# A change to a kernel

A Trainium2 kernel in raw Bass. Each change is traced through the code before it is run; then its result is given, and at the end why.

## The inputs

From the reference program:

~~~python
kernel_name = 'mk_gnn_resnorm_d4_gnn_r8_2b8d7e'
~~~

The reference program's inputs, by name, type and shape:

~~~text
x: float32 [6250, 64]
src: int32 [206250]
dst: int32 [206250]
edge_type_32: int32 [206250]
edge_weight1: float32 [206250, 1]
L0_gnn_weight: float32 [32, 64, 64]
L0_gnn_E_per_rel: int32 [32]
L1_gnn_Ws: float32 [3, 64, 64]
L1_gnn_bs: float32 [3, 64]
L1_gnn_W_out: float32 [64, 64]
L1_gnn_b_out: float32 [64]
L2_gnn_W1: float32 [128, 129]
L2_gnn_b1: float32 [128]
L2_gnn_W2: float32 [64, 128]
L2_gnn_b2: float32 [64]
L2_gnn_W_ih: float32 [192, 64]
L2_gnn_b_ih: float32 [192]
L2_gnn_W_hh: float32 [192, 64]
L2_gnn_b_hh: float32 [192]
L3_gnn_weight: float32 [64, 64]
L3_gnn_bias: float32 [64]
~~~

## The kernel

This version passes the check below. Parts that the changes do not touch are left out, as marked.

~~~python
import concourse.bass as bass
import numpy as np
from concourse import mybir
from concourse.alu_op_type import AluOpType as ALU
# ... lines 5 to 10 stand in the diff
N = 6250
E = 206250
D = 64
HID = 128
R = 32
NB = (N + P - 1) // P
NP = NB * P
ET = (E + P - 1) // P
HALF = 13
RING = 2 * HALF
ITER = ET // RING
# ... lines 22 to 29 stand in the diff
        return ctx.enter_context(nc.sbuf_tensor(name, shape, dt))
    m.src = sb("src", [P, ET], I32)
    m.dst = sb("dst", [P, ET], I32)
    m.rel = sb("rel", [P, ET], I32)
# ... lines 34 to 58 stand in the diff
    m.bout = sb("bout", [P, D])
    m.wa = sb("wa", [D, HID])
    m.wb = sb("wb", [D, HID])
    m.wc = sb("wc", [P, HID])
    m.bh = sb("bh", [P, HID])
    m.w2 = sb("w2", [HID, D])
    m.b2 = sb("b2", [P, D])
    m.wih = sb("wih", [D, 3 * D])
    m.whh = sb("whh", [D, 3 * D])
    m.bih = sb("bih", [P, 3 * D])
    m.bhh = sb("bhh", [P, 3 * D])
    m.w3 = sb("w3", [D, D])
    m.b3 = sb("b3", [P, D])
# ... lines 72 to 81 stand in the diff
    return m
def load(nc, m, a):
    with nc.semaphore("loaded") as loaded, nc.semaphore("iotas") as iotas, nc.semaphore("ready") as ready, \
# ... lines 85 to 91 stand in the diff
        @block.sync
        def _(sp):
            for t, name in plain:
                sp.dma_start(t[:], a[name]).then_inc(loaded, 16)
            sp.dma_start(m.x[:], a["x"].rearrange("(b p) d -> p b d", p=P)).then_inc(loaded, 16)
            for t, name in row_bias:
                sp.dma_start(t[:], a[name].partition_broadcast(P)).then_inc(loaded, 16)
            sp.dma_start(m.b1[:], a["b1"].partition_broadcast(P)).then_inc(loaded, 16)
        @block.gpsimd
        def _(pool):
            pool.iota(m.iota[:], [[1, P]], base=0, channel_multiplier=0,
                      allow_small_or_imprecise_dtypes=True).then_inc(iotas, 1)
            pool.iota(m.iota_p[:], [[1, 1]], base=0, channel_multiplier=1,
                      allow_small_or_imprecise_dtypes=True).then_inc(iotas, 1)
            pool.memset(m.ident[:], 0.0).then_inc(ident_zero, 1)
            pool.wait_ge(ident_zero, 1)
            pool.affine_select(out=m.ident[:], in_=m.ident[:], compare_op=ALU.not_equal, fill=1.0, base=0,
                               pattern=[[-1, P]], channel_multiplier=1).then_inc(iotas, 1)
        @block.tensor
        def _(pe):
            pe.wait_ge(ready, 3)
            for c in range(4):
                w = ET // 4
                nc.tensor.matmul(m.ps[:, c, 0:w], m.ones[:], m.tmp[0:1, :, :].rearrange("p b d -> p (b d)")[:, c * w:(c + 1) * w],
                                 start=True, stop=True).then_inc(based, 1)
# ... lines 117 to 123 stand in the diff
            dve.tensor_copy(m.local[:], m.dst[:]).then_inc(ready, 1)
            dve.wait_ge(ready, 3)
            dve.wait_ge(based, 4)
            w = ET // 4
            for c in range(4):
                dve.tensor_tensor(m.local[:, c * w:(c + 1) * w], m.local[:, c * w:(c + 1) * w], m.ps[:, c, 0:w],
                                  ALU.subtract)
# ... lines 131 to 140 stand in the diff
        t = table.rearrange("(n r) d -> n (r d)", r=R)
# ... lines 142 to 154 stand in the diff
            if b >= 2:
                e.wait_ge(stored[b % 2], 16 * (b // 2))
            o = y[:, b % 2, lo * half:(lo + 1) * half]
            i = m.ps[:, 4 * (b % 2) + 2 * lo:4 * (b % 2) + 2 * lo + 2, :].rearrange("p q c -> p (q c)")
            (e.copy(o, i) if lo else e.tensor_copy(o, i)).then_inc(copied, 1)
        @block.vector
        def _(dve):
            for b in range(NB):
                copy(dve, b, dve_copied, 0)
        @block.scalar
        def _(act):
            for b in range(NB):
# ... lines 167 to 172 stand in the diff
                sp.dma_start(t[b * P:(b + 1) * P, :], y[:, b % 2, :]).then_inc(stored[b % 2], 16)
            for i in range(2):
                sp.wait_ge(stored[i], 16 * ((NB + 1 - i) // 2))
def window_starts(nc, m, engine, i, u):
    if u % HALF == 0:
        _, m.starts = nc.values_load_multi_w_load_instructions(
# ... lines 179 to 262 stand in the diff
        window_q = flat[:, 0:HALF, :]
        turned_hot = other[:, 0:2, :]
        act_in = other[:, 2:4, :]
        act_out = other[:, 4:6, :]
        block = ctx.enter_context(nc.Block())
        def wait(e, sem, count, so_far=0):
            if not isinstance(count, int) or count > 0:
                e.wait_ge(sem, so_far + count)
        @block.scalar
        def _(act):
            def stage(i, h):
                act.copy(m.stage[:, h * HALF:(h + 1) * HALF],
                         m.src[:, bass.ds(i * RING + h * HALF, HALF)]).then_inc(staged, 1)
            def turn(i, u):
                g = i * RING + u
                act.wait_ge(spread, g + 1)
                wait(act, hidden, g - 1)
                act.copy(turned_hot[:, u % 2, :], m.ps[:, 2 + u % 2, 0:P]).then_inc(turned, 1)
            def relu(i, u):
                g = i * RING + u
                act.wait_ge(hidden, g + 1)
                wait(act, summed, g - 1, tiles0)
                act.activation(act_out[:, u % 2, :], m.ps[:, 4 + u % 2, 0:HID], ACT.Relu).then_inc(activated, 1)
# ... lines 286 to 303 left out
        def _(pool):
            def gather(i):
# ... lines 306 to 316 left out
        def _(sp):
            def fetch(i):
                for u in range(RING):
                    g = i * RING + u
                    base = window_starts(nc, m, sp, i, u)
# ... lines 322 to 327 left out
        def _(pe):
# ... lines 329 to 342 left out
            def total(i, u):
                g = i * RING + u
                wait(pe, added, g - 1, tiles0)
                pe.wait_ge(activated, g + 1)
                nc.tensor.matmul(m.ps[:, u % 2, 0:P], act_out[:, u % 2, :], m.onehot[:, u, :], start=True,
                                 stop=True).then_inc(summed, 1)
# ... lines 349 to 363 left out
        def _(dve):
            def compare(i, u):
                dve.tensor_scalar(m.onehot[:, u, :], m.iota[:], m.local[:, bass.ds(i * RING + u, 1)], None,
                                  ALU.is_equal).then_inc(compared, 1)
            def bias(i, u):
                g = i * RING + u
                dve.wait_ge(landed[u % RING], 16 * iters0 + 16 * i + 16 * (u // RING) + 16)
                wait(dve, hidden, g - 1)
                dve.scalar_tensor_tensor(act_in[:, u % 2, :], m.wc[:], m.attr[:, bass.ds(g, 1)],
                                         m.feat[:, u % RING, :], op0=ALU.mult, op1=ALU.add).then_inc(biased, 1)
            def add(i, u):
                g = i * RING + u
                base = window_starts(nc, m, dve, i, u)
                dve.wait_ge(summed, tiles0 + g + 1)
                wait(dve, added, g, tiles0)
                window = m.acc[:, bass.ds(base, P)]
                dve.tensor_tensor(window, window, m.ps[:, u % 2, 0:P], ALU.add).then_inc(added, 1)
            def steps(i, last):
                for u in range(RING):
                    if not last or u + 2 < RING:
                        bias(i, u + 2)
                    add(i, u)
                    if not last:
                        compare(i + 1, u)
            dve.memset(m.acc[:], 0.0).then_inc(cleared, 1)
            for u in range(RING):
# ... lines 390 to 396 stand in the diff
            steps(ITER - 1, True)
def products(nc, m, name, width, per_bank, operands, dest):
    groups = [range(g, min(g + per_bank, NB)) for g in range(0, NB, per_bank)]
    multiplied, copied = m.multiplied, m.copied
# ... lines 401 to 403 left out
    with nc.Block() as block:
        @block.tensor
        def _(pe):
            for g, blocks in enumerate(groups):
                if g >= 8:
                    pe.wait_ge(copied[g % 2], copies0[g % 2] + (g - 8) // 2 + 1)
                for j, b in enumerate(blocks):
                    pairs = operands(b)
                    for k, (w, x) in enumerate(pairs):
                        last = nc.tensor.matmul(m.ps[0:w.shape[1], g % 8, j * width:(j + 1) * width], w, x,
                                                start=k == 0, stop=k == len(pairs) - 1)
                last.then_inc(multiplied, 1)
        def copy(e, g, put):
            blocks = groups[g]
            e.wait_ge(multiplied, groups0 + g + 1)
            rows = operands(0)[0][0].shape[1]
            put(dest(blocks[0], len(blocks)), m.ps[0:rows, g % 8, 0:len(blocks) * width]).then_inc(copied[g % 2], 1)
        @block.vector
        def _(dve):
            for g in range(0, len(groups), 2):
                copy(dve, g, dve.tensor_copy)
        @block.scalar
        def _(act):
            for g in range(1, len(groups), 2):
                copy(act, g, act.copy)
def transpose_rows(nc, m, rows, out=None):
# ... lines 430 to 442 left out
def per_feature(t, width=D):
    return t.unsqueeze(1).broadcast_to([P, NB, width])
def layer_norm(nc, m, update, out_dram=None):
    total, mean, rstd = m.st
    with nc.semaphore("step") as step, nc.semaphore("stored") as stored, nc.Block() as block:
        @block.vector
        def _(dve):
# ... lines 450 to 465 left out
        def _(act):
            act.wait_ge(step, 4)
            act.activation(m.tmp[:], m.x[:], ACT.Square).then_inc(step, 1)
            act.wait_ge(step, 7)
            act.activation(mean[:], total[:], ACT.Sqrt).then_inc(step, 1)
        if out_dram is not None:
            @block.sync
            def _(sp):
                sp.wait_ge(step, 10)
                full = N // P
                sp.dma_start(out_dram[0:full * P, :].rearrange("(b p) d -> p b d", p=P),
                             m.x[:, 0:full, :]).then_inc(stored, 16)
                sp.dma_start(out_dram[full * P:N, :], m.x[0:N - full * P, full, :]).then_inc(stored, 16)
                sp.wait_ge(stored, 32)
def degrees(nc, m):
    with nc.semaphore("step") as step, nc.Block() as block:
        @block.vector
        def _(dve):
# ... lines 484 to 493 left out
        def _(act):
            act.wait_ge(step, 3)
            act.activation(m.st[2][:], m.st[0][:], ACT.Sqrt).then_inc(step, 1)
            act.activation(m.dinv3[:], m.st[1][:], ACT.Sqrt).then_inc(step, 1)
def scale_and_store(nc, m, rows, scale, table, bias=None, width=D):
    with nc.semaphore("scaled") as scaled, nc.semaphore("stored") as stored, nc.Block() as block:
        @block.vector
        def _(dve):
            if scale is not None:
                dve.tensor_tensor(rows, rows, per_node(scale), ALU.mult).then_inc(scaled, 1)
            if bias is not None:
                dve.tensor_tensor(rows, rows, per_feature(bias, width), ALU.add).then_inc(scaled, 1)
        @block.sync
        def _(sp):
            if scale is not None or bias is not None:
                sp.wait_ge(scaled, 1)
            sp.dma_start(table[0:NP, :].rearrange("(b p) d -> p b d", p=P), rows).then_inc(stored, 16)
            sp.wait_ge(stored, 16)
def gcn_finish(nc, m, bias):
    r = m.rows[:, :, 0:D]
    with nc.semaphore("step") as step, nc.Block() as block:
        @block.vector
        def _(dve):
            dve.tensor_tensor(m.cur[:], r, m.h[:], ALU.add).then_inc(step, 1)
            dve.wait_ge(step, 1)
            dve.tensor_tensor(m.cur[:], m.cur[:], per_node(m.dinv1), ALU.mult).then_inc(step, 1)
            dve.wait_ge(step, 2)
            dve.tensor_tensor(m.cur[:], m.cur[:], per_feature(bias), ALU.add).then_inc(step, 1)
            dve.wait_ge(step, 3)
            dve.tensor_scalar(m.cur[:], m.cur[:], 0.0, None, ALU.max)
def add_bias(nc, m, rows, bias, scale=None, by_degree=False):
    with nc.semaphore("step") as step, nc.Block() as block:
        @block.vector
        def _(dve):
# ... lines 528 to 536 left out
def gru(nc, m, aggrT):
    r, z, n = m.h, m.tmp, m.rows
    rz = lambda lo: (m.bih[:, lo:lo + D], m.bhh[:, lo:lo + D])
    for lo, out in ((0, r), (D, z)):
# ... lines 541 to 548 left out
    with nc.semaphore("step") as step, nc.Block() as block:
        @block.vector
        def _(dve):
            at = 0
            for lo, g in ((0, r), (D, z)):
                for b in rz(lo):
                    if at:
                        dve.wait_ge(step, at)
                    dve.tensor_tensor(g[:], g[:], per_feature(b), ALU.add).then_inc(step, 1)
                    at += 1
            for part, b in ((i_n, m.bih), (h_n, m.bhh)):
                dve.tensor_tensor(part, part, per_feature(b[:, 2 * D:3 * D]), ALU.add).then_inc(step, 1)
            dve.wait_ge(step, 8)
            dve.tensor_tensor(h_n, h_n, r[:], ALU.mult).then_inc(step, 1)
            dve.wait_ge(step, 9)
            dve.tensor_tensor(h_n, h_n, i_n, ALU.add).then_inc(step, 1)
            dve.wait_ge(step, 11)
            dve.tensor_tensor(m.cur[:], m.x[:], h_n, ALU.subtract).then_inc(step, 1)
            dve.wait_ge(step, 12)
            dve.tensor_tensor(m.cur[:], m.cur[:], z[:], ALU.mult).then_inc(step, 1)
# ... lines 569 to 571 left out
        def _(act):
            act.wait_ge(step, 6)
            act.activation(r[:], r[:], ACT.Sigmoid).then_inc(step, 1)
            act.activation(z[:], z[:], ACT.Sigmoid).then_inc(step, 1)
            act.wait_ge(step, 10)
            act.activation(h_n, h_n, ACT.Tanh).then_inc(step, 1)
def build(nc, a, out):
# ... lines 579 to 589 stand in the diff
        layer_norm(nc, m, m.rows[:, :, 0:D])
        for i in range(3):
# ... lines 592 to 598 stand in the diff
        project(nc, m, m.wout[:], m.h, D)
        add_bias(nc, m, m.h[:], m.bout[:])
        layer_norm(nc, m, m.h[:])
        transpose_rows(nc, m, m.x)
        project(nc, m, m.wa[:], m.rows, HID)
        scale_and_store(nc, m, m.rows[:], None, p_table)
        project(nc, m, m.wb[:], m.rows, HID)
        scale_and_store(nc, m, m.rows[:], None, q_table, bias=m.bh[:], width=HID)
        with nc.semaphore("padded") as padded, nc.Block() as block:
            @block.sync
            def _(sp):
                sp.dma_start(q_table[NP:NP + P, :], m.ident[:]).then_inc(padded, 16)
                sp.wait_ge(padded, 16)
        edge_mlp_sum(nc, m, p_table, q_table)
        sums_to_rows(nc, m, HID, m.w2[:], m.cur, D)
        add_bias(nc, m, m.cur[:], m.b2[:], by_degree=True)
        transpose_rows(nc, m, m.cur, m.acc[0:D, 0:NP])
        gru(nc, m, m.acc[0:D, 0:NP])
        layer_norm(nc, m, m.cur[:])
# ... lines 618 to 624 stand in the diff
def kernel(**inputs):
    import numpy as _np
    import concourse.bacc as _bacc
    from concourse import mybir as _mybir
    from concourse.bass_utils import run_bass_kernel_spmd as _run
# ... lines 630 to 639 left out
        "attr": by_tile(v["edge_weight1"]), "w0": v["L0_gnn_weight"].transpose(1, 0, 2).reshape(D, R * D),
# ... lines 641 to 656 left out
~~~

## The check

Each version is built for the chip and then run in the instruction-level simulator with its race detector on. The run must end, and the outputs must be finite and agree with the reference within bounds. A version can fail by a data race, a semaphore race, a deadlock, NaN or inf, wrong values, a read of memory that it has not written, or a refusal by the build. The simulator fills memory that was never written with NaN and refuses most reads of bytes that still belong to an earlier tile.

## Change 1, to the kernel above

~~~diff
--- before.py
+++ after.py
@@ -5,6 +5,8 @@
 from contextlib import ExitStack
 F32 = mybir.dt.float32
 I32 = mybir.dt.int32
+F16 = mybir.dt.float16
+BF16 = mybir.dt.bfloat16
 ACT = mybir.ActivationFunctionType
 AX = mybir.AxisListType
 P = 128
@@ -22,8 +24,31 @@
 assert ITER * RING == ET
 EPS = 1e-5
 BANK = 512
+WIN = 8
+WT = 4
+NW = NP // WIN
+KEYS = WIN * NB
+CHUNK = BANK
+NC = (NP + CHUNK - 1) // CHUNK
+TAIL = NP - (NC - 1) * CHUNK
+PIECE = 7
+NPIECE = NB // PIECE
+GROUP = 8
+assert NPIECE * PIECE == NB and NW * WIN == NP and WT * P * 4 <= 2048
 class Mem:
     pass
+def edge_semaphores(sem, name):
+    s = Mem()
+    s.landed = [sem(f"{name}landed{u}") for u in range(RING)]
+    s.staged = sem(name + "staged")
+    s.compared, s.summed, s.added = sem(name + "compared"), sem(name + "summed"), sem(name + "added")
+    s.cleared = sem(name + "cleared")
+    s.passes = 0
+    return s
+def edge_buffers(flat):
+    feat = flat[:, 0:RING * HID].rearrange("p (u d) -> p u d", u=RING)
+    onehot = flat[:, RING * HID:RING * (HID + P)].rearrange("p (u d) -> p u d", u=RING)
+    return feat, onehot, flat[:, RING * (HID + P):RING * (HID + P + 1)].bitcast(I32)
 def alloc(nc, ctx):
     m = Mem()
     def sb(name, shape, dt=F32):
@@ -34,25 +59,39 @@
     m.src_rel = sb("src_rel", [P, ET], I32)
     m.attr = sb("attr", [P, ET])
     m.local = sb("local", [P, ET])
-    m.stage = sb("stage", [P, RING], I32)
-    m.feat = sb("feat", [P, RING, HID])
-    m.onehot = sb("onehot", [P, RING, P])
-    m.acc = sb("acc", [P, NP + P])
-    m.xT = sb("xT", [D, NP])
     m.x = sb("x", [P, NB, D])
-    m.cur = sb("cur", [P, NB, D])
-    m.h = sb("h", [P, NB, D])
-    m.rows = sb("rows", [P, NB, HID])
-    m.tmp = sb("tmp", [P, NB, D])
+    store = sb("store", [P, RING * (HID + P + 1)])
+    m.feat, m.onehot, m.stage = edge_buffers(store)
+    m.sums = store[:, 0:4 * CHUNK].rearrange("p (k a n) -> p k a n", k=2, a=2)
+    m.keys = store[:, 0:2 * WT * KEYS].bitcast(F16).rearrange("p (k j n) -> p k j n", k=4, j=WT)
+    at = 2 * WT * KEYS
+    m.los = store[:, at:at + 2 * WT * P].bitcast(BF16).rearrange("p (k j n) -> p k j n", k=4, j=WT)
+    m.bases = store[:, at + 2 * WT * P:at + 2 * WT * P + NW]
+    m.arena = sb("arena", [P, NP + P + NP + NB * (HID + 3 * D)])
+    at = 0
+    def take(columns, d=None, rows=P):
+        nonlocal at
+        at += columns
+        flat = m.arena[0:rows, at - columns:at]
+        return flat if d is None else flat.rearrange("p (b d) -> p b d", d=d)
+    m.acc = take(NP + P)
+    m.h = take(NB * D, D)
+    m.xT = take(NP, rows=D)
+    m.parts = m.arena[:, at - NP:at].bitcast(BF16)[:, 0:NB * 3 * D].rearrange("p (b d) -> p b d", d=3 * D)
+    m.wide = m.arena[:, at:at + NB * (HID + 2 * D)]
+    m.rows = take(NB * HID, HID)
+    m.tmp = take(NB * D, D)
+    m.cur = take(NB * D, D)
     m.deg = sb("deg", [P, NB])
     m.dinv1 = sb("dinv1", [P, NB])
     m.dinv3 = sb("dinv3", [P, NB])
     m.st = [sb(f"st{i}", [P, NB]) for i in range(3)]
     m.ident = sb("ident", [P, P])
+    m.twice = sb("twice", [P, D])
+    m.fast = sb("fast", [1, 1], I32)
     m.iota = sb("iota", [P, P])
     m.iota_p = sb("iota_p", [P, 1])
     m.ones = sb("ones", [1, P])
-    m.w0 = sb("w0", [D, R * D])
     m.w1 = sb("w1", [D, 3, D])
     m.wout = sb("wout", [D, D])
     m.b1 = sb("b1", [P, 3, D])
@@ -72,10 +111,13 @@
     m.ps = ctx.enter_context(nc.psum_tensor("ps", [P, 8, BANK], F32))
     def sem(name):
         return ctx.enter_context(nc.semaphore(name))
-    m.landed = [sem(f"landed{u}") for u in range(RING)]
-    m.staged = sem("staged")
-    m.compared, m.summed, m.added = sem("compared"), sem("summed"), sem("added")
-    m.passes = 0
+    m.always = edge_semaphores(sem, "")
+    m.general = edge_semaphores(sem, "general_")
+    m.arrived = [sem(f"arrived{j}") for j in range(NPIECE)]
+    m.piece_used = sem("piece_used")
+    m.left_a, m.left_b = sem("left_a"), sem("left_b")
+    m.joined, m.chunk_out = sem("joined"), sem("chunk_out")
+    m.dense_passes = 0
     m.multiplied = sem("multiplied")
     m.copied = [sem("dve_copied"), sem("act_copied")]
     m.groups, m.copies = 0, [0, 0]
@@ -85,7 +127,7 @@
             nc.semaphore("based") as based, nc.semaphore("ident_zero") as ident_zero, nc.Block() as block:
         row_bias = [(m.bout, "bout"), (m.bh, "bh"), (m.b2, "b2"), (m.bih, "bih"), (m.bhh, "bhh"), (m.b3, "b3"),
                     (m.wc, "wc")]
-        plain = [(m.src, "src"), (m.dst, "dst"), (m.rel, "rel"), (m.attr, "attr"), (m.xT, "xT"), (m.w0, "w0"),
+        plain = [(m.src, "src"), (m.dst, "dst"), (m.rel, "rel"), (m.attr, "attr"),
                  (m.w1, "w1"), (m.wout, "wout"), (m.wa, "wa"), (m.wb, "wb"), (m.w2, "w2"), (m.wih, "wih"),
                  (m.whh, "whh"), (m.w3, "w3")]
         total = 16 * (len(row_bias) + len(plain) + 2)
@@ -117,7 +159,6 @@
         @block.vector
         def _(dve):
             dve.memset(m.ones[:], 1.0).then_inc(ready, 1)
-            dve.memset(m.feat[:], 1.0)
             dve.wait_ge(loaded, total)
             dve.tensor_copy(m.tmp[0:1, :, :].rearrange("p b d -> p (b d)")[:, 0:ET], m.dst[0:1, :]).then_inc(ready, 1)
             dve.scalar_tensor_tensor(m.src_rel[:], m.src[:], float(R), m.rel[:], op0=ALU.mult, op1=ALU.add)
@@ -131,10 +172,13 @@
         @block.scalar
         def _(act):
             act.wait_ge(iotas, 3)
+            act.copy(m.twice[0:D, :], m.ident[0:D, 0:D])
+            act.copy(m.twice[D:P, :], m.ident[D:P, D:P])
             act.wait_ge(loaded, total)
-def relation_table(nc, m, table):
+def relation_table(nc, m, weights, xT, table):
     y = m.rows[:, 0:2 * R * D // HID, :].rearrange("p b d -> p (b d)").rearrange("p (k c) -> p k c", k=2)
-    with nc.semaphore("rel_multiplied") as multiplied, \
+    with nc.sbuf_tensor("w0", [D, R * D], F32) as w0, nc.semaphore("w0_loaded") as w0_loaded, \
+            nc.semaphore("rel_multiplied") as multiplied, \
             nc.semaphore("rel_act_copied") as act_copied, nc.semaphore("rel_dve_copied") as dve_copied, \
             nc.semaphore("stored0") as stored0, nc.semaphore("stored1") as stored1, nc.Block() as block:
         stored = [stored0, stored1]
@@ -142,13 +186,14 @@
         half = R * D // 2
         @block.tensor
         def _(pe):
+            pe.wait_ge(w0_loaded, 32)
             for b in range(NB):
                 if b >= 2:
                     pe.wait_ge(act_copied, b - 1)
                     pe.wait_ge(dve_copied, b - 1)
                 for q in range(4):
                     k = nc.tensor.matmul(m.ps[:, 4 * (b % 2) + q, :], m.xT[:, b * P:(b + 1) * P],
-                                         m.w0[:, q * BANK:(q + 1) * BANK], start=True, stop=True)
+                                         w0[:, q * BANK:(q + 1) * BANK], start=True, stop=True)
                 k.then_inc(multiplied, 1)
         def copy(e, b, copied, lo):
             e.wait_ge(multiplied, b + 1)
@@ -167,6 +212,8 @@
                 copy(act, b, act_copied, 1)
         @block.sync
         def _(sp):
+            sp.dma_start(w0[:], weights).then_inc(w0_loaded, 16)
+            sp.dma_start(m.xT[:], xT).then_inc(w0_loaded, 16)
             for b in range(NB):
                 sp.wait_ge(act_copied, b + 1)
                 sp.wait_ge(dve_copied, b + 1)
@@ -179,84 +226,394 @@
             m.dst[0:1, bass.ds(i * RING + u, HALF)], engines=(engine.engine,), min_val=0, max_val=N - 1,
             skip_runtime_bounds_check_because="a destination is one of the N nodes")
     return m.starts[u % HALF]
+def edge_sum_programs(nc, m, s, table, index, width, rows):
+    landed, staged, compared, summed, added, cleared = s.landed, s.staged, s.compared, s.summed, s.added, s.cleared
+    tiles0, iters0 = s.passes * ET, s.passes * ITER
+    clears0 = s.passes
+    s.passes += 1
+    def scalar(act):
+        def stage(i, first):
+            for h in range(2):
+                if not first:
+                    act.wait_ge(summed, tiles0 + RING * (i - 1) + HALF * (h + 1))
+                act.copy(m.stage[:, h * HALF:(h + 1) * HALF],
+                         index[:, bass.ds(i * RING + h * HALF, HALF)]).then_inc(staged, 1)
+        stage(0, True)
+        with act.Fori(1, ITER) as i:
+            stage(i, False)
+    def gpsimd(pool):
+        def gather(i):
+            for u in range(RING):
+                if u % HALF == 0:
+                    pool.wait_ge(staged, 2 * iters0 + 2 * i + u // HALF + 1)
+                    pool.nop(nofuse=True)
+                pool.indirect_dma_start(m.feat[:, u, 0:width], None, table,
+                                        bass.IndirectOffsetOnAxis(ap=m.stage[:, u:u + 1], axis=0)
+                                        ).then_inc(landed[u], 16)
+        gather(0)
+        with pool.Fori(1, ITER) as i:
+            gather(i)
+    def tensor(pe):
+        def tiles(i, first):
+            for u in range(RING):
+                pe.wait_ge(landed[u], 16 * iters0 + 16 * i + 16)
+                pe.wait_ge(compared, tiles0 + RING * i + u + 1)
+                if not (first and u < 2):
+                    pe.wait_ge(added, tiles0 + RING * i + u - 1)
+                nc.tensor.matmul(m.ps[0:rows, u % 2, 0:P], m.feat[:, u, 0:rows], m.onehot[:, u, :],
+                                 start=True, stop=True).then_inc(summed, 1)
+        if rows > width:
+            pe.wait_ge(cleared, 2)
+        tiles(0, True)
+        with pe.Fori(1, ITER) as i:
+            tiles(i, False)
+    def vector(dve):
+        def compare(i, u):
+            dve.tensor_scalar(m.onehot[:, u, :], m.iota[:], m.local[:, bass.ds(i * RING + u, 1)], None,
+                              ALU.is_equal).then_inc(compared, 1)
+        def add(i, u, first):
+            base = window_starts(nc, m, dve, i, u)
+            dve.wait_ge(summed, tiles0 + RING * i + u + 1)
+            if not (first and u == 0):
+                dve.wait_ge(added, tiles0 + RING * i + u)
+            window = m.acc[0:rows, bass.ds(base, P)]
+            dve.tensor_tensor(window, window, m.ps[0:rows, u % 2, 0:P], ALU.add).then_inc(added, 1)
+        dve.memset(m.acc[0:rows, :], 0.0).then_inc(cleared, 1)
+        if rows > width:
+            dve.memset(m.feat[:, :, width:rows], 1.0).then_inc(cleared, 1)
+        for u in range(RING):
+            compare(0, u)
+        dve.wait_ge(cleared, clears0 + 1)
+        def tiles(i, first):
+            for u in range(RING):
+                add(i, u, first)
+                compare(i + 1, u)
+        tiles(0, True)
+        with dve.Fori(1, ITER - 1) as i:
+            tiles(i, False)
+        for u in range(RING):
+            add(ITER - 1, u, False)
+    return {"scalar": scalar, "gpsimd": gpsimd, "tensor": tensor, "vector": vector}
 def edge_sum(nc, m, table, index, width, rows):
     with ExitStack() as ctx:
-        cleared = ctx.enter_context(nc.semaphore("cleared"))
-        landed, staged, compared, summed, added = m.landed, m.staged, m.compared, m.summed, m.added
-        tiles0, iters0 = m.passes * ET, m.passes * ITER
-        m.passes += 1
+        programs = edge_sum_programs(nc, m, m.always, table, index, width, rows)
         block = ctx.enter_context(nc.Block())
+        block.scalar(programs["scalar"])
+        block.gpsimd(programs["gpsimd"])
+        block.tensor(programs["tensor"])
+        block.vector(programs["vector"])
+def adjacency(nc, m, counts, starts_dram):
+    with ExitStack() as ctx:
+        def sb(name, shape, dt=F32):
+            return ctx.enter_context(nc.sbuf_tensor(name, shape, dt))
+        def sem(name):
+            return ctx.enter_context(nc.semaphore(name))
+        above = NB * CHUNK
+        key = m.arena[:, above:above + ET]
+        lo = m.arena[:, above + ET:above + 2 * ET]
+        pick = sb("pick", [P, GROUP, WT])
+        picked = sem("picked")
+        firsts = m.rows[:].rearrange("p b d -> p (b d)")[:, 0:ET]
+        passed = m.rows[:].rearrange("p b d -> p (b d)")[:, ET:2 * ET]
+        part = m.rows[:].rearrange("p b d -> p (b d)")[:, 2 * ET:3 * ET].bitcast(I32)
+        cols = (NW + P - 1) // P
+        edge_of = sb("edge_of", [P, 2, cols])
+        before = sb("before", [P, 2, cols])
+        start = sb("start", [P, cols])
+        start_i = sb("start_i", [P, cols], I32)
+        wide = sb("wide", [P, cols])
+        wides = sb("wides", [P, 1])
+        ones = sb("ones_col", [P, 1])
+        starts = sb("starts", [1, cols * P], I32)
+        base = m.bases
+        key_iota = sb("key_iota", [P, KEYS], F16)
+        lo_iota = sb("lo_iota", [P, P], BF16)
+        keys = m.keys
+        los = m.los
+        out = m.arena[:, 0:NB * CHUNK].bitcast(F16).rearrange("p (k h n) -> p k h n", k=2, h=NB)
+        iotas, step, moved, summed_wide = sem("iotas"), sem("step"), sem("moved"), sem("summed_wide")
+        keyed, lowed, counted, kept = sem("keyed"), sem("lowed"), sem("counted"), sem("kept")
+        stored = [sem("chunk_stored0"), sem("chunk_stored1")]
+        block = ctx.enter_context(nc.Block())
+        def windows(c, group):
+            n = (CHUNK if c < NC - 1 else TAIL) // WIN // GROUP
+            return n, (1 if c == 0 else 0)
+        def window_tiles(engine, c, i):
+            _, regs = nc.values_load_multi_w_load_instructions(
+                starts[0:1, bass.ds(c * (CHUNK // WIN) + i * GROUP, GROUP)], engines=(engine.engine,), min_val=0,
+                max_val=ET - WT, skip_runtime_bounds_check_because="clipped to that where it is computed")
+            return regs
+        @block.gpsimd
+        def _(pool):
+            pool.iota(key_iota[:].rearrange("p (h n) -> p h n", n=WIN), [[1, NB], [NB, WIN]], base=0,
+                      channel_multiplier=0, allow_small_or_imprecise_dtypes=True).then_inc(iotas, 1)
+            pool.iota(lo_iota[:], [[1, P]], base=0, channel_multiplier=0,
+                      allow_small_or_imprecise_dtypes=True).then_inc(iotas, 1)
+            pool.iota(base[:], [[KEYS, NW]], base=0, channel_multiplier=0,
+                      allow_small_or_imprecise_dtypes=True).then_inc(iotas, 1)
+            for k in range(2):
+                pool.iota(edge_of[:, k, :], [[WIN, cols]], base=k * WIN, channel_multiplier=cols * WIN,
+                          allow_small_or_imprecise_dtypes=True).then_inc(iotas, 1)
+            pool.wait_ge(iotas, 5)
+            def low(c, i, first):
+                for u in range(GROUP):
+                    w = c * (CHUNK // WIN) + i * GROUP + u
+                    pool.wait_ge(picked, w + 1)
+                    pool.nop(nofuse=True)
+                    if not (first and u < 4):
+                        pool.wait_ge(counted, w - 3)
+                        pool.nop(nofuse=True)
+                    for j in range(WT):
+                        last = pool.tensor_scalar(los[:, u % 4, j, :], lo_iota[:], pick[:, u, j:j + 1], None,
+                                                  ALU.is_equal)
+                    last.then_inc(lowed, 1)
+            for c in range(NC):
+                n, peeled = windows(c, 0)
+                if peeled:
+                    low(c, 0, True)
+                with pool.Fori(peeled, n) as i:
+                    low(c, i, False)
+        @block.vector
+        def _(dve):
+            dve.tensor_scalar(part, m.src[:], 7, None, ALU.arith_shift_right).then_inc(step, 1)
+            dve.wait_ge(step, 1)
+            dve.tensor_copy(passed, part).then_inc(step, 1)
+            dve.tensor_copy(key, m.dst[:]).then_inc(step, 1)
+            dve.wait_ge(step, 3)
+            dve.scalar_tensor_tensor(key, key, float(NB), passed, op0=ALU.mult, op1=ALU.add)
+            dve.scalar_tensor_tensor(lo, passed, -float(P), m.src[:], op0=ALU.mult, op1=ALU.add).then_inc(step, 1)
+            dve.tensor_tensor(firsts, m.dst[:], m.local[:], ALU.subtract).then_inc(step, 1)
+            dve.memset(ones[:], 1.0)
+            dve.wait_ge(iotas, 5)
+            at = 5
+            for k in range(2):
+                for j in range(cols):
+                    dve.wait_ge(step, at)
+                    dve.tensor_scalar(passed, firsts, edge_of[:, k, j:j + 1], 0.0, ALU.is_lt, ALU.add,
+                                      accum_out=before[:, k, j:j + 1]).then_inc(step, 1)
+                    at += 1
+            dve.wait_ge(step, at)
+            dve.tensor_scalar(start[:], before[:, 0, :], -1.0, 0.0, ALU.add, ALU.max).then_inc(step, 1)
+            dve.wait_ge(step, at + 1)
+            dve.tensor_scalar(start[:], start[:], float(ET - WT), None, ALU.min).then_inc(step, 1)
+            dve.wait_ge(step, at + 2)
+            dve.tensor_copy(start_i[:], start[:]).then_inc(step, 1)
+            dve.tensor_tensor(wide[:], before[:, 1, :], start[:], ALU.subtract).then_inc(step, 1)
+            dve.wait_ge(step, at + 4)
+            dve.tensor_scalar(wide[:], wide[:], float(WT), None, ALU.is_gt).then_inc(step, 1)
+            dve.wait_ge(step, at + 5)
+            dve.tensor_reduce(wides[:], wide[:], axis=AX.X, op=ALU.add).then_inc(step, 1)
+            dve.wait_ge(summed_wide, 1)
+            dve.tensor_scalar(m.fast[:], m.ps[0:1, 0, 0:1], 0.5, None, ALU.is_lt).then_inc(step, 1)
+            dve.wait_ge(moved, 32)
+            dve.wait_ge(step, at + 7)
+            def compare(c, i, first):
+                tiles = window_tiles(dve, c, i)
+                for u in range(GROUP):
+                    w = c * (CHUNK // WIN) + i * GROUP + u
+                    if not (first and u < 4):
+                        dve.wait_ge(counted, w - 3)
+                    for j in range(WT):
+                        last = dve.tensor_scalar(keys[:, u % 4, j, :], key_iota[:], base[:, bass.ds(w, 1)],
+                                                 key[:, bass.ds(tiles[u] + j, 1)], ALU.add, ALU.is_equal)
+                    last.then_inc(keyed, 1)
+            for c in range(NC):
+                n, peeled = windows(c, 0)
+                if peeled:
+                    compare(c, 0, True)
+                with dve.Fori(peeled, n) as i:
+                    compare(c, i, False)
+        @block.tensor
+        def _(pe):
+            at = 5 + 2 * cols
+            pe.wait_ge(step, at + 6)
+            nc.tensor.matmul(m.ps[0:1, 0, 0:1], wides[:], ones[:], start=True, stop=True).then_inc(summed_wide, 1)
+            pe.wait_ge(step, at + 7)
+            def count(c, i, first):
+                for u in range(GROUP):
+                    w = c * (CHUNK // WIN) + i * GROUP + u
+                    pe.wait_ge(keyed, w + 1)
+                    pe.wait_ge(lowed, w + 1)
+                    if not first:
+                        pe.wait_ge(kept, w - 7)
+                    for j in range(WT):
+                        last = nc.tensor.matmul(m.ps[:, u, 0:KEYS], los[:, u % 4, j, :], keys[:, u % 4, j, :],
+                                                start=j == 0, stop=j == WT - 1)
+                    last.then_inc(counted, 1)
+            for c in range(NC):
+                n, peeled = windows(c, 0)
+                if peeled:
+                    count(c, 0, True)
+                with pe.Fori(peeled, n) as i:
+                    count(c, i, False)
         @block.scalar
         def _(act):
-            def stage(i, first):
-                for h in range(2):
+            act.wait_ge(moved, 32)
+            act.wait_ge(step, 5)
+            def choose(c, i, first):
+                tiles = window_tiles(act, c, i)
+                for u in range(GROUP):
                     if not first:
-                        act.wait_ge(summed, tiles0 + RING * (i - 1) + HALF * (h + 1))
-                    act.copy(m.stage[:, h * HALF:(h + 1) * HALF],
-                             index[:, bass.ds(i * RING + h * HALF, HALF)]).then_inc(staged, 1)
-            stage(0, True)
-            with act.Fori(1, ITER) as i:
-                stage(i, False)
+                        act.wait_ge(lowed, c * (CHUNK // WIN) + (i - 1) * GROUP + u + 1)
+                    act.copy(pick[:, u, :], lo[:, bass.ds(tiles[u], WT)]).then_inc(picked, 1)
+            def keep(c, i):
+                for u in range(GROUP):
+                    w = c * (CHUNK // WIN) + i * GROUP + u
+                    act.wait_ge(counted, w + 1)
+                    act.copy(out[:, c % 2, :, bass.ds(i * (GROUP * WIN) + u * WIN, WIN)],
+                             m.ps[:, u, 0:KEYS].rearrange("p (h n) -> p h n", n=WIN)).then_inc(kept, 1)
+            for c in range(NC):
+                if c >= 2:
+                    act.wait_ge(stored[c % 2], 16 * NPIECE * (c // 2))
+                n, peeled = windows(c, 0)
+                if peeled:
+                    choose(c, 0, True)
+                    keep(c, 0)
+                with act.Fori(peeled, n) as i:
+                    choose(c, i, False)
+                    keep(c, i)
+        @block.sync
+        def _(sp):
+            sp.wait_ge(step, 5 + 2 * cols + 3)
+            sp.dma_start(starts_dram.rearrange("(p k) -> p k", p=P), start_i[:]).then_inc(moved, 16)
+            sp.wait_ge(moved, 16)
+            sp.dma_start(starts[:], starts_dram.rearrange("(a w) -> a w", a=1)).then_inc(moved, 16)
+            for c in range(NC):
+                n = CHUNK if c < NC - 1 else TAIL
+                sp.wait_ge(kept, c * (CHUNK // WIN) + n // WIN)
+                for j in range(NPIECE):
+                    sp.dma_start(counts[c, j].rearrange("p (h n) -> p h n", n=CHUNK)[:, :, 0:n],
+                                 out[:, c % 2, j * PIECE:(j + 1) * PIECE, 0:n]).then_inc(stored[c % 2], 16)
+            for k in range(2):
+                sp.wait_ge(stored[k], 16 * NPIECE * ((NC + 1 - k) // 2))
+def dense_sum_programs(nc, m, counts, parts, ring, sums):
+    passes = m.dense_passes
+    m.dense_passes += 1
+    chunks0, pieces0 = passes * NC, passes * NC * NPIECE
+    arrived, used, left_a, left_b, joined, chunk_out = m.arrived, m.piece_used, m.left_a, m.left_b, m.joined, m.chunk_out
+    def wait(e, sem, count, so_far):
+        if not isinstance(count, int) or count > 0:
+            e.wait_ge(sem, so_far + count)
+    def chunks(e, program):
+        program(0, 0, CHUNK)
+        program(1, 1, CHUNK)
+        with e.Fori(1, (NC - 1) // 2) as i:
+            for k in range(2):
+                program(2 * i + k, k, CHUNK)
+        program(NC - 1, (NC - 1) % 2, TAIL)
+    def sync(sp):
+        def load(c, k, n):
+            for j in range(NPIECE):
+                wait(sp, used, NPIECE * (c - 1) + j + 1, pieces0)
+                piece = counts[bass.ds(c, 1), j].rearrange("a p (h n) -> p (a h) n", n=CHUNK)
+                sp.dma_start(ring[:, j, :, 0:n], piece[:, :, 0:n]).then_inc(arrived[j], 16)
+        chunks(sp, load)
+    def tensor(pe):
+        def join(c, k, n):
+            pe.wait_ge(left_a, chunks0 + c + 1)
+            pe.wait_ge(left_b, chunks0 + c + 1)
+            wait(pe, chunk_out, c - 1, chunks0)
+            nc.tensor.matmul(m.ps[0:D, 4 + k, 0:n], m.twice[:], sums[:, k, 0, 0:n], start=True, stop=False)
+            nc.tensor.matmul(m.ps[0:D, 4 + k, 0:n], m.ident[0:D, 0:D], sums[0:D, k, 1, 0:n], start=False,
+                             stop=True).then_inc(joined, 1)
+        def multiply(c, k, n):
+            wait(pe, left_a, c - 1, chunks0)
+            wait(pe, left_b, c - 1, chunks0)
+            for j in range(NPIECE):
+                pe.wait_ge(arrived[j], 16 * chunks0 + 16 * c + 16)
+                for h in range(PIECE):
+                    b = j * PIECE + h
+                    nc.tensor.matmul(m.ps[:, k, 0:n], parts[:, b, 0:2 * D], ring[:, j, h, 0:n], start=b == 0,
+                                     stop=b == NB - 1)
+                    last = nc.tensor.matmul(m.ps[0:D, 2 + k, 0:n], parts[:, b, 2 * D:3 * D], ring[:, j, h, 0:n],
+                                            start=b == 0, stop=b == NB - 1)
+                last.then_inc(used, 1)
+            if not isinstance(c, int) or c > 0:
+                join(c - 1, 1 - k, CHUNK)
+        chunks(pe, multiply)
+        join(NC - 1, (NC - 1) % 2, TAIL)
+    def scalar(act):
+        def leave(c, k, n):
+            act.wait_ge(used, pieces0 + NPIECE * (c + 1))
+            wait(act, joined, c - 1, chunks0)
+            act.copy(sums[:, k, 0, 0:n], m.ps[:, k, 0:n]).then_inc(left_a, 1)
+        chunks(act, leave)
+    def vector(dve):
+        def put(c, k, n):
+            dve.wait_ge(joined, chunks0 + c + 1)
+            dve.tensor_copy(m.acc[0:D, bass.ds(c * CHUNK, n)], m.ps[0:D, 4 + k, 0:n]).then_inc(chunk_out, 1)
+        def leave(c, k, n):
+            dve.wait_ge(used, pieces0 + NPIECE * (c + 1))
+            wait(dve, joined, c - 1, chunks0)
+            dve.tensor_copy(sums[0:D, k, 1, 0:n], m.ps[0:D, 2 + k, 0:n]).then_inc(left_b, 1)
+            if not isinstance(c, int) or c > 0:
+                put(c - 1, 1 - k, CHUNK)
+        chunks(dve, leave)
+        put(NC - 1, (NC - 1) % 2, TAIL)
+    return {"sync": sync, "tensor": tensor, "scalar": scalar, "vector": vector}
+def split(nc, m, rows, parts):
+    with nc.semaphore("step") as step, nc.Block() as block:
+        @block.vector
+        def _(dve):
+            rest, left = m.tmp[:], rows
+            at = 0
+            for k in range(3):
+                dve.tensor_copy(parts[:, :, k * D:(k + 1) * D], left).then_inc(step, 1)
+                at += 1
+                dve.wait_ge(step, at)
+                if k < 2:
+                    dve.tensor_tensor(rest, left, parts[:, :, k * D:(k + 1) * D], ALU.subtract).then_inc(step, 1)
+                    at += 1
+                    dve.wait_ge(step, at)
+                    left = rest
+def neighbour_sum(nc, m, rows, table, counts):
+    with ExitStack() as ctx:
+        parts = m.parts
+        split(nc, m, rows, parts)
+        ring = m.wide.bitcast(F16).rearrange("p (j h n) -> p j h n", j=NPIECE, h=PIECE)
+        sums = m.sums
+        dense = dense_sum_programs(nc, m, counts, parts, ring, sums)
+        gather = edge_sum_programs(nc, m, m.general, table, m.src, D, D)
+        block = ctx.enter_context(nc.Block())
+        def either(engine, name):
+            fast = nc.values_load(m.fast[:], engines=(engine.engine,), min_val=0, max_val=1,
+                                  skip_runtime_bounds_check_because="the result of a comparison")
+            with engine.If(fast == 1):
+                if name in dense:
+                    dense[name](engine)
+                else:
+                    engine.nop()
+            with engine.Else():
+                if name in gather:
+                    gather[name](engine)
+                else:
+                    engine.nop()
+        @block.sync
+        def _(sp):
+            either(sp, "sync")
         @block.gpsimd
         def _(pool):
-            def gather(i):
-                for u in range(RING):
-                    if u % HALF == 0:
-                        pool.wait_ge(staged, 2 * iters0 + 2 * i + u // HALF + 1)
-                        pool.nop(nofuse=True)
-                    pool.indirect_dma_start(m.feat[:, u, 0:width], None, table,
-                                            bass.IndirectOffsetOnAxis(ap=m.stage[:, u:u + 1], axis=0)
-                                            ).then_inc(landed[u], 16)
-            gather(0)
-            with pool.Fori(1, ITER) as i:
-                gather(i)
+            either(pool, "gpsimd")
         @block.tensor
         def _(pe):
-            def tiles(i, first):
-                for u in range(RING):
-                    pe.wait_ge(landed[u], 16 * iters0 + 16 * i + 16)
-                    pe.wait_ge(compared, tiles0 + RING * i + u + 1)
-                    if not (first and u < 2):
-                        pe.wait_ge(added, tiles0 + RING * i + u - 1)
-                    nc.tensor.matmul(m.ps[0:rows, u % 2, 0:P], m.feat[:, u, 0:rows], m.onehot[:, u, :],
-                                     start=True, stop=True).then_inc(summed, 1)
-            tiles(0, True)
-            with pe.Fori(1, ITER) as i:
-                tiles(i, False)
-        @block.vector
-        def _(dve):
-            def compare(i, u):
-                dve.tensor_scalar(m.onehot[:, u, :], m.iota[:], m.local[:, bass.ds(i * RING + u, 1)], None,
-                                  ALU.is_equal).then_inc(compared, 1)
-            def add(i, u, first):
-                base = window_starts(nc, m, dve, i, u)
-                dve.wait_ge(summed, tiles0 + RING * i + u + 1)
-                if not (first and u == 0):
-                    dve.wait_ge(added, tiles0 + RING * i + u)
-                window = m.acc[0:rows, bass.ds(base, P)]
-                dve.tensor_tensor(window, window, m.ps[0:rows, u % 2, 0:P], ALU.add).then_inc(added, 1)
-            dve.memset(m.acc[0:rows, :], 0.0).then_inc(cleared, 1)
-            for u in range(RING):
-                compare(0, u)
-            dve.wait_ge(cleared, 1)
-            def tiles(i, first):
-                for u in range(RING):
-                    add(i, u, first)
-                    compare(i + 1, u)
-            tiles(0, True)
-            with dve.Fori(1, ITER - 1) as i:
-                tiles(i, False)
-            for u in range(RING):
-                add(ITER - 1, u, False)
+            either(pe, "tensor")
+        @block.scalar
+        def _(act):
+            either(act, "scalar")
+        @block.vector
+        def _(dve):
+            either(dve, "vector")
 def edge_mlp_sum(nc, m, table, q):
     with ExitStack() as ctx:
         sem = lambda name: ctx.enter_context(nc.semaphore(name))
-        landed, staged, compared, summed, added = m.landed, m.staged, m.compared, m.summed, m.added
-        tiles0, iters0 = m.passes * ET, m.passes * ITER
-        m.passes += 1
+        s = m.always
+        landed, staged, compared, summed, added, cleared = s.landed, s.staged, s.compared, s.summed, s.added, s.cleared
+        tiles0, iters0 = s.passes * ET, s.passes * ITER
+        clears0 = s.passes + 1
+        s.passes += 1
         fetched = [sem(f"fetched{u}") for u in range(HALF)]
-        names = ("cleared", "spread", "turned", "hidden", "biased", "activated")
-        cleared, spread, turned, hidden, biased, activated = map(sem, names)
+        names = ("spread", "turned", "hidden", "biased", "activated")
+        spread, turned, hidden, biased, activated = map(sem, names)
         flat = m.h[:].rearrange("p b d -> p (b d)").rearrange("p (k c) -> p k c", c=HID) if NB % 2 == 0 else \
             m.h[:, 0:NB - 1, :].rearrange("p (k two) d -> p k (two d)", two=2)
         other = m.tmp[:, 0:NB - 1, :].rearrange("p (k two) d -> p k (two d)", two=2)
@@ -390,7 +747,7 @@
                 compare(0, u)
             bias(0, 0)
             bias(0, 1)
-            dve.wait_ge(cleared, 1)
+            dve.wait_ge(cleared, clears0 + 1)
             steps(0, False)
             with dve.Fori(1, ITER - 1) as i:
                 steps(i, False)
@@ -579,11 +936,14 @@
     rel_table = nc.dram_tensor("rel_table", (NP * R, D), F32).ap()
     h_table = nc.dram_tensor("h_table", (NP, D), F32).ap()
     p_table = nc.dram_tensor("p_table", (NP, HID), F32).ap()
+    counts = nc.dram_tensor("counts", (NC, NPIECE, P, PIECE * CHUNK), F16).ap()
+    starts = nc.dram_tensor("window_starts", ((NW + P - 1) // P * P,), I32).ap()
     q_table = nc.dram_tensor("q_table", (NP + P, HID), F32).ap()
     with ExitStack() as ctx:
         m = alloc(nc, ctx)
         load(nc, m, a)
-        relation_table(nc, m, rel_table)
+        adjacency(nc, m, counts, starts)
+        relation_table(nc, m, a["w0"], a["xT"], rel_table)
         edge_sum(nc, m, rel_table, m.src_rel, D, D + 1)
         sums_to_rows(nc, m, D + 1, m.ident[0:D + 1, 0:D + 1], m.rows, D + 1)
         degrees(nc, m)
@@ -592,7 +952,7 @@
             transpose_rows(nc, m, m.cur if i else m.x)
             project(nc, m, m.w1[:, i, :], m.h, D)
             scale_and_store(nc, m, m.h[:], m.dinv1, h_table)
-            edge_sum(nc, m, h_table, m.src, D, D)
+            neighbour_sum(nc, m, m.h[:], h_table, counts)
             sums_to_rows(nc, m, D, m.ident[0:D, 0:D], m.rows, D)
             gcn_finish(nc, m, m.b1[:, i, :])
         transpose_rows(nc, m, m.cur)
@@ -618,7 +978,7 @@
         transpose_rows(nc, m, m.x)
         project(nc, m, m.w3[:], m.h, D)
         scale_and_store(nc, m, m.h[:], m.dinv3, h_table)
-        edge_sum(nc, m, h_table, m.src, D, D)
+        neighbour_sum(nc, m, m.h[:], h_table, counts)
         sums_to_rows(nc, m, D, m.ident[0:D, 0:D], m.cur, D)
         add_bias(nc, m, m.cur[:], m.b3[:], scale=m.dinv3)
         layer_norm(nc, m, m.cur[:], out)
~~~

### Trace

1. The diff by hunk.
   - Constants: P=128, NB=49, NP=6272, ET=1612, ITER=62, WIN=8, NW=784, KEYS=392, NC=13, TAIL=128, NPIECE=7.
   - `alloc`: `store` holds feat/onehot/stage or sums/keys/los/bases. `arena` holds acc, h, xT, rows, tmp and cur, with `parts` and `wide` as views. `twice`, `fast` and new semaphores appear.
   - `load`: drops xT, w0 and the memset of feat, and fills `twice`.
   - `relation_table`: loads w0 and xT itself.
   - `edge_sum` becomes programs. `adjacency`, `dense_sum_programs`, `split` and `neighbour_sum` are new.
   - `edge_mlp_sum`: `cleared` becomes shared. `build`: calls rewired.

2. Space in bytes.
   - Six ET arrays take 38688, x 12544, store 26·257·4=26728 and arena 28352·4=113408. The weights and biases take 8192, and the small tensors (deg, dinv, st, ident, twice, fast, iotas, ones) 2976. The sum is 202536.
   - `w0` adds 8192 for 210728, against about 212992 usable per the Trainium skill's SBUF page. The old layout comes to about 210468.
   - `adjacency` adds about 4956 in its own scope, without w0. Everything fits.

3. Views.
   - Arena offsets: acc 0, h 6400, xT 9536, rows 15808, tmp 22080, cur 25216, end 28352.
   - `parts` needs 9408 bf16 of 12544. `wide` is 12544 words, or 25088 fp16 = 7·7·512.
   - In `store`, keys take 3136 words, los 1024 and bases 784, ending at 4944 of 6682. Sums take 2048.
   - In `adjacency`, `out` covers 0 to 25088, key ends at 26700 and lo at 28312. All are in bounds.

4. Does removing `dve.memset(m.feat[:], 1.0)` leave the ones column unwritten? With width 64 and rows 65, `dve.memset(m.feat[:, :, width:rows], 1.0).then_inc(cleared, 1)` writes column 64, and PE does `pe.wait_ge(cleared, 2)`. The gathers write columns 0 to 63 only. The MLP pass presumably gathers whole rows (that line is left out).

5. Does the shared `cleared` count agree? Always-pass 0 raises it to 2. The MLP takes `clears0 = s.passes + 1` = 2 and waits for 3, which its own memset supplies. The general set gains one per pass and waits clears0+1. The early wait for 1 in pass 0 is met by the acc memset, first on the strict FIFO VectorE queue.

6. `adjacency` preparation.
   - Steps: part 1, passed 2, key 3, lo 4, firsts 5. Then come 2·7 accumulations to 19, start 20, clip 21, start_i 22, wide 23, is_gt 24, reduce 25 and fast 26.
   - SP waits 5+14+3=22. PE waits 25, then 26. VectorE waits 19, 20, 21, 23, 24 and 26. Each matches its producer.
   - The second key write has no increment, but the later lo and firsts on the same queue do, and their counts are awaited before key is used.
   - `moved` is awaited at 16 before the dependent DRAM read is issued, and readers wait for 32.

7. Values.
   - `firsts` = dst−local is the tile's first destination on every partition. Window w=7p+j gets start=max(before−1,0), clipped to 1608.
   - The key is dst·49+src//128, below 2^24. The iota h+49n is at most 391, exact in fp16, and the base is 392w. Both pointer scalars are fp32, so their dtypes agree.
   - Padding windows give 1612−1608=4, not above 4. An average window has 264 edges, so about 3 or 4 tiles. A denser graph selects the general branch.
   - The count of lo against (h,n) lands at out[lo,h,dst], which matches the "(b p) d -> p b d" rows.

8. `adjacency` ring, c=0.
   - Windows 0 to 3 go free. Window 4 waits counted ≥1, so slot 0 has been consumed. PE on window 8 waits kept ≥1, so bank 0 has been read.
   - Choose for group i waits lowed (i−1)·8+u+1, so the pick slot is free.
   - At c=1, i=0 the wait is 64−8+u+1, the preceding group.
   - At c=12 there are two groups, and SP waits kept 768+16.
   - ScalarE chooses eight windows, then keeps eight. PE's first group needs no kept, so no cycle forms.
   - `out` slot reuse at c=2 waits for 112=16·7, all of chunk 0's stores. Final totals are 7 and 6 chunks.

9. Does `out` slot 1 overwrite scratch in rows? That scratch is last read by step 19. ScalarE writes slot 1 only after counted, which follows keyed, issued after VectorE's step-26 wait. Closed by that chain.

10. `dense_sum` runs.
   - Chunks are 0, 1, then 2i+k for i=1..5, then 12: thirteen in all.
   - Load of piece j at c=1 waits used ≥ j+1. Arrived is 16(c+1), with one DMA per semaphore in flight.
   - Multiply at c=2 waits left ≥1 before reusing banks 0 and 2. Leave at c=2 waits joined ≥1 before reusing sums slot 0. Join of chunk 2 waits chunk_out ≥1 for bank 4.
   - VectorE does leave(c) before put(c−1), while PE does multiply(c) before join(c−1), which needs leave(c−1). There is no circular wait.
   - Banks k, 2+k and 4+k are separate, so the interleaved accumulation groups do not clear each other's written bits.
   - The tail writes and reads 128 columns. acc[0:64] is covered through 6272.

11. Liveness around `neighbour_sum`. `parts` overlays xT after project has used it, and `ring` overlays rows, tmp and cur. `gcn_finish` needs h, which lies outside `wide`, while rows is refilled by `sums_to_rows`. `split` waits after every step, and its block ends before the ring loads. `twice` stacks two identities, so join adds the first two parts, and ident adds the third. Three bf16 pieces retain about fp32 precision.

12. Is xT ready in `relation_table`? Both loads increment `w0_loaded`, and PE waits for the full 32, which only complete DMAs reach. Adjacency's stores from the same bytes were awaited before its block closed.

13. Branching. `fast` is 0 or 1, written in an earlier block and never rewritten, so all engines choose alike. Counters of the untaken branch stay unused by the taken one. The Trainium skill does not state a rule on mixing bf16 stationary with fp16 moving data; both are 2-byte non-fp32 types.

14. Forecast: no step leaves an open fault. The riskiest new access is `out` and `ring` overlaying live scratch, closed by the keyed/counted chain and by the separate blocks. Residual doubt rests on builder acceptance of the mixed dtypes and on the accumulator form. A pass is expected.

Verdict before the run: it passes the check (chance of passing: 80 in 100).

### Result

The version passed the check.

## Why change 1 passed

A near version was refused by the build:

~~~text
AssertionError: ran out of SBUF while allocating tensor los (dt.bfloat16[128, 4, 4, 128]); need 4096B, have 1760B (base=227584, top=229344)
  line 1011, in kernel: build(nc, a, out)
  line 942, in build: adjacency(nc, m, counts, starts)
  line 329, in adjacency: los = sb("los", [P, 4, WT, P], BF16)
  line 305, in sb: return ctx.enter_context(nc.sbuf_tensor(name, shape, dt))
~~~

From that version to this one:

~~~diff
--- before.py
+++ after.py
@@ -65,4 +65,7 @@
     m.sums = store[:, 0:4 * CHUNK].rearrange("p (k a n) -> p k a n", k=2, a=2)
     m.keys = store[:, 0:2 * WT * KEYS].bitcast(F16).rearrange("p (k j n) -> p k j n", k=4, j=WT)
+    at = 2 * WT * KEYS
+    m.los = store[:, at:at + 2 * WT * P].bitcast(BF16).rearrange("p (k j n) -> p k j n", k=4, j=WT)
+    m.bases = store[:, at + 2 * WT * P:at + 2 * WT * P + NW]
     m.arena = sb("arena", [P, NP + P + NP + NB * (HID + 3 * D)])
     at = 0
@@ -323,9 +326,9 @@
         ones = sb("ones_col", [P, 1])
         starts = sb("starts", [1, cols * P], I32)
-        base = sb("base", [P, NW])
+        base = m.bases
         key_iota = sb("key_iota", [P, KEYS], F16)
         lo_iota = sb("lo_iota", [P, P], BF16)
         keys = m.keys
-        los = sb("los", [P, 4, WT, P], BF16)
+        los = m.los
         out = m.arena[:, 0:NB * CHUNK].bitcast(F16).rearrange("p (k h n) -> p k h n", k=2, h=NB)
         iotas, step, moved, summed_wide = sem("iotas"), sem("step"), sem("moved"), sem("summed_wide")
~~~

The change could most easily have broken on space. The rule comes from the message: an `sb` tensor must fit below `top`. In the near version `los` needed 4096 B, with 227584 already taken under a top of 229344. That left 1760 B, so it was 2336 B short.

The version that passed makes both tensors views: `m.los = store[:, at:at + 2 * WT * P].bitcast(BF16)...` and `m.bases = store[:, at + 2 * WT * P:at + 2 * WT * P + NW]`, used through `base = m.bases` and `los = m.los`. They free 4096 B and 3136 B. By arithmetic, moving either one alone would also have fitted (not run).

The views are safe. Keys end at word 3136, los at 4160 and bases at 4944 of the 6682 in `store`, so they are disjoint. Feat, onehot and stage share `store`, but `edge_sum` uses them in a block after that of `adjacency`. The ones column, lost with `dve.memset(m.feat[:], 1.0)`, is rewritten by `dve.memset(m.feat[:, :, width:rows], 1.0).then_inc(cleared, 1)`, and PE waits with `pe.wait_ge(cleared, 2)`.

`w0` adds 8192 B, but only in the scope of `relation_table`, after the scope of `adjacency` has ended.

On a chip. No chip run of this version is shown, and a pass in the simulator leaves that open.

The trace in hindsight. The forecast was right. Step 2 decided it, with step 3 for the views: 202536 B persistent, 210728 with `w0`, 4956 for the tensors of `adjacency`; all recount. The same sum with `base` and `los` added back gives 12188 for `adjacency`, 214724 in all, above the 212992 that step 2 used, which agrees with the refusal. Step 4's "presumably gathers whole rows" and step 11's use of `project` and `sums_to_rows` rest on left-out lines. The result settles step 14's doubt about the builder accepting bf16 with fp16 and the accumulator form. The branch that `fast` did not select is not shown by the run.

To carry over. When a change packs scratch into shared buffers, add the persistent bytes to each scope's own tensors separately, and check that views in one buffer are disjoint, or that their users run in other blocks with their DMAs awaited before the block closes (as in step 12), in the untaken branch or in an order that waits close (as in step 9).
